# A change to a kernel

A Trainium2 kernel in raw Bass. Each change is traced through the code before it is run; then its result is given, and at the end why.

## The inputs

The reference program's inputs, by name, type and shape:

~~~text
L0_attn_x: float32 [4, 1024, 128]
L0_attn_log_A_diag: float32 [128, 16]
L0_attn_B_w: float32 [16, 128]
L0_attn_C_w: float32 [128, 16]
L0_attn_D_vec: float32 [128]
L0_ffn_ln1_w: float32 [128]
L0_ffn_ln1_b: float32 [128]
L0_ffn_ln2_w: float32 [128]
L0_ffn_ln2_b: float32 [128]
L0_ffn_conv_w: float32 [128, 1, 3]
L0_ffn_attn_w: float32 [128, 384]
L0_ffn_proj_w: float32 [128, 128]
L0_ffn_router_w: float32 [128, 4]
L0_ffn_expert_wv: float32 [4, 128, 1024]
L0_ffn_expert_proj: float32 [4, 512, 128]
~~~

## The kernel

This version passes the check below. Parts that the changes do not touch are left out, as marked.

~~~python
from contextlib import ExitStack
import numpy as np
import concourse.bass as bass
from concourse import mybir
F32 = mybir.dt.float32
BF16 = mybir.dt.bfloat16
U32 = mybir.dt.uint32
ALU = mybir.AluOpType
ACT = mybir.ActivationFunctionType
AX_X = mybir.AxisListType.X
P = 128
NB = 4
T = 1024
D = 128
S = 16
CH = 8
G = D * S // P
# ... lines 18 to 20 left out
KT = T // P
NE = 4
DFF = 512
FT = DFF // P
EPS = 1e-5
# ... lines 26 to 31 stand in the diff
SCALE = float(1.0 / np.sqrt(np.float32(HD)))
VC = 9
VW = 32
C_IDENT, C_MASKQ, C_MASKK = 0, P, 2 * P
C_COS, C_SIN = 3 * P, 3 * P + T
C_DS = C_SIN + T
C_DD = C_DS + S
C_PU = C_DD + 8
C_PI = C_PU + 1
C_CM = C_PI + CH
C_ONE = C_CM + CH
C_LOW = C_ONE + P
C_K = C_LOW + P
# ... lines 45 to 51 stand in the diff
    c[:, C_IDENT:C_IDENT + P] = np.eye(P)
    c[:, C_MASKQ:C_MASKQ + P] = np.where(n[None, :] > n[:, None], MASKED, 0.0)
    c[:, C_MASKK:C_MASKK + P] = np.where(n[:, None] > n[None, :], MASKED, 0.0)
    inv = (1.0 / 10000.0 ** (np.arange(0, HD, 2, dtype=np.float32) / HD)).astype(np.float32)
    freq = np.arange(T, dtype=np.float32)[None, :] * inv[:, None]
    d = n % HD
    c[:, C_COS:C_COS + T] = np.cos(freq)[d % (HD // 2)]
    c[:, C_SIN:C_SIN + T] = np.sin(freq)[d % (HD // 2)] * np.where(d < HD // 2, -1, 1)[:, None]
    c[:, C_DS:C_DS + S] = (n % S)[:, None] == np.arange(S)[None, :]
    c[:, C_DD:C_DD + 8] = (n // S)[:, None] == np.arange(8)[None, :]
    j = n // S
    r = np.arange(CH)
    c[:, C_PU] = -(CH - 1 - j)
    c[:, C_PI:C_PI + CH] = -np.maximum(r[None, :] - j[:, None], 0)
    c[:, C_CM:C_CM + CH] = r[None, :] >= j[:, None]
    c[:, C_ONE:C_ONE + P] = 1.0
    c[:, C_LOW:C_LOW + P] = n[:, None] < n[None, :]
    c[:, C_K:C_K + NB * KT] = P * np.arange(NB * KT)
# ... lines 70 to 75 stand in the diff
        self.eng, self.sem, self.base, self.n = eng, sem, 0, 0
    def done(self, ins):
        ins.then_inc(self.sem, 1)
        self.n += 1
    def sync(self):
        self.eng.wait_ge(self.sem, self.base + self.n)
    def link(self, ins):
        self.done(ins)
        self.sync()
# ... lines 85 to 103 left out
def place(n, heads, i):
    at = heads.index(i)
    per = 4 if n == 128 else 2 if n == 256 else 1
    return at // per, (at % per) * n
def layer_kernel(nc, const, x, log_a, b_w, c_w, d_vec, ln1_w, ln1_b, ln2_w, ln2_b, conv_w,
                 attn_w, proj_w, router_w, expert_wv, expert_proj, out):
    ctx = ExitStack()
    with ctx:
        def sb(name, shape, dt=F32):
            return ctx.enter_context(nc.sbuf_tensor(name, shape, dt))
        def sem(name):
            return ctx.enter_context(nc.semaphore(name))
        cst = sb("cst", [P, C_COS])
        small = sb("small", [P, C_ALL - C_DS])
        def con(at, n):
            return small[:, at - C_DS:at - C_DS + n]
# ... lines 120 to 122 left out
        mask_k = sb("mask_k", [P, P], BF16)
        w_qkv = sb("w_qkv", [P, 3 * D])
        w_rot = sb("w_rot", [P, 2 * D])
        w_proj = sb("w_proj", [P, D])
        w_router = sb("w_router", [P, NE])
        vecs = sb("vecs", [P, 8])
        x1 = sb("x1", [P, NB, CH, D])
        v_all = sb("v_all", [P, NB, KT, NH, VC])
        o_all = sb("o_all", [P, NB, KT, D])
# ... lines 132 to 138 stand in the diff
                self.at = region
            def __call__(self, name, shape, dt=F32):
                size = int(np.prod(shape[1:])) * (2 if dt == BF16 else 4)
                t = nc.alloc_sbuf_tensor_at(name, shape, dt, offset=self.at)
                self.at += -(-size // 64) * 64
                assert self.at <= nc.sbuf_usable_end, (name, self.at)
                return t
        ra = Region()
        cos = ra("cos", [P, T])
# ... lines 148 to 194 left out
        m_part = [rb(f"m_part{j}", [32, P], BF16) for j in range(3)]
        rden = [rb(f"rden{n}", [P, 4, 4]) for n in range(2)]
        w_exp = rb("w_exp", [P, NE, WE])
        rc = Region()
# ... lines 199 to 205 stand in the diff
        hvc = [rc(f"hvc{u}", [P, 4, CH]) for u in range(2)]
        scc = [rc(f"scc{u}", [P, 4, CH]) for u in range(2)]
        lmax = [rc(f"lmax{u}", [P, CH]) for u in range(2)]
        pick = [rc(f"pick{u}", [P, CH, NE]) for u in range(2)]
        left = [rc(f"left{u}", [P, CH]) for u in range(2)]
        rowc = [rc(f"rowc{u}", [P, NE]) for u in range(2)]
        incl = [rc(f"incl{u}", [P, CH, NE]) for u in range(2)]
        offs = [rc(f"offs{u}", [P, NE]) for u in range(2)]
        rank = [rc(f"rank{u}", [P, CH]) for u in range(2)]
        count = rc("count", [P, NE])
        zero8 = rc("zero8", [P, CH])
# ... lines 217 to 222 stand in the diff
        jump_e = rc("jump_e", [P, NE])
        past = rc("past", [P, TILES, NE])
        past_j = rc("past_j", [P, TILES, NE])
# ... lines 226 to 245 stand in the diff
        s_weights = sem("weights_loaded")
        s_experts = sem("experts_loaded")
        s_set_act = sem("setup_act")
        s_set_dve = sem("setup_dve")
# ... lines 250 to 295 left out
        s_on = sem("half_normalised")
# ... lines 297 to 301 left out
        s_acc = [sem(f"acc_started{u}") for u in range(2)]
        s_varc = [sem(f"variance2_ready{u}") for u in range(2)]
        s_sdc = [sem(f"deviation2_ready{u}") for u in range(2)]
        s_zz = [sem(f"zz_ready{u}") for u in range(2)]
# ... lines 306 to 310 left out
        s_rp = [sem(f"ranks_ready{u}") for u in range(2)]
        s_dest = [sem(f"rows_chosen{u}") for u in range(2)]
        s_scat = [sem(f"tokens_scattered{u}") for u in range(2)]
        s_zfree = [sem(f"zz_free{u}") for u in range(2)]
# ... lines 315 to 332 stand in the diff
        block = ctx.enter_context(nc.Block())
        VC_CREDIT = ROPE_CREDIT = CAST3_CREDIT = 1
        STORED_CREDIT = 16
        MR_CREDIT, EX_CREDIT, PV_CREDIT, OC_CREDIT, OT_CREDIT = 2, 2, 4, 1, 2
        OTR_CREDIT, OUT_CREDIT, ZFREE_CREDIT, PK_CREDIT = 1, 16, 1, 1
        NMU, NEU = len(MAXU), len(EXPU)
        STAGE = 16 * 13
        MROW = 16 * 3
        HALF0 = sum(1 for e in EXPU if e[0] == 0)
        def tile_turn(k, slot):
            if isinstance(k, int):
                return 16 * (k // 4 + 1)
            return 4 * (k - slot) + 16
        @block.sync
        def _(sp):
            for dst, src in (
                (cst[:, :], const[:, 0:C_COS]), (small[:, :], const[:, C_DS:C_ALL]),
# ... lines 350 to 353 left out
            ):
                sp.dma_start(dst, src).then_inc(s_params, 16)
            for u in range(2):
                sp.dma_start(xt[u][:, :, :], x_v[u]).then_inc(s_x[u], 16)
            for dst, src in (
                (w_qkv[:, :], attn_w), (cos[:, :], const[:, C_COS:C_COS + T]),
                (sin[:, :], const[:, C_SIN:C_SIN + T]),
                (w_proj[:, :], proj_w), (w_router[:, :], router_w),
                (vecs[:, 0:1], ln1_w.rearrange("(d o) -> d o", o=1)),
                (vecs[:, 1:2], ln1_b.rearrange("(d o) -> d o", o=1)),
                (vecs[:, 2:3], ln2_w.rearrange("(d o) -> d o", o=1)),
                (vecs[:, 3:4], ln2_b.rearrange("(d o) -> d o", o=1)),
                (vecs[:, 4:7], conv_w.rearrange("c o k -> c (o k)")),
            ):
                sp.dma_start(dst, src).then_inc(s_weights, 16)
# ... lines 369 to 379 stand in the diff
                        for j, s, credit in ((0, s_cast1, 0), (1, s_cast2, 0), (2, s_cast3, CAST3_CREDIT)):
                            sp.wait_ge(s[k], 2 * i + u + 1 + credit)
                            dst = dram[2 * i + u].rearrange("h j d t -> j h d t")[j]
                            sp.dma_start(dst, part[k][j][:, :]
                                         ).then_inc(s_stored[k], 16)
            for k in range(2):
                sp.wait_ge(s_stored[k], 16 * 3 * NB + STORED_CREDIT)
            sp.wait_ge(s_clear, 2)
            def stage(b, g):
                q_g = q_parts[b].rearrange("h j d t -> (j d) h t")[:, 4 * g:4 * g + 4, :]
                k_g = k_parts[b].rearrange("h j d t -> (j d) h t")[:, 4 * g:4 * g + 4, :]
                for i in range(3):
                    sp.dma_start(qs[g][24 * i:24 * i + 24, :, :], q_g).then_inc(s_stage[g], 16)
                    for j in range(3):
                        at = 24 * i + 8 * j
                        sp.dma_start(ks[g][at:at + 8, :, :], k_g[8 * i:8 * i + 8]).then_inc(s_stage[g], 16)
                sp.dma_start(qs[g][96:99, :, :], zero3[:, :].unsqueeze(1).broadcast_to([3, 4, T])
                             ).then_inc(s_stage[g], 16)
            def max_rows(n, g):
                sp.wait_ge(s_mp, n + 1)
                for j in range(3):
                    sp.dma_start(qs[g][96 + j:97 + j, :, :], m_part[j][:, :]).then_inc(s_mrow, 16)
            for g in range(HG):
                stage(0, g)
                if g == 1:
                    for e in range(NE):
                        sp.dma_start(w_exp[:, e, 0:2 * DFF], expert_wv[e]).then_inc(s_experts, 16)
# ... lines 407 to 409 left out
            for g in range(HG):
                if g >= 1:
                    max_rows(g - 1, g - 1)
                if g >= 2:
                    sp.wait_ge(s_es, NEU * (g - 1))
                    stage(1, g - 2)
            with sp.Fori(1, NB - 1) as b:
                for g in range(HG):
                    max_rows(4 * b + g - 1, (g + 3) % 4)
                    sp.wait_ge(s_es, NEU * (4 * b + g - 1))
                    stage(b + 1 if g >= 2 else b, (g + 2) % 4)
            for g in range(HG):
                n = 4 * (NB - 1) + g
                max_rows(n - 1, (g + 3) % 4)
                if g < 2:
# ... lines 425 to 431 stand in the diff
            sp.wait_ge(s_tail, 16 * NE)
# ... lines 433 to 456 stand in the diff
        def _(pe):
            mm = nc.tensor.matmul
            def tp(out_, in_, k=P):
                return nc.tensor.transpose(out_, in_, ident[0:k, 0:k])
            pe.sem_inc(s_mr, MR_CREDIT)
            pe.sem_inc(s_ex, EX_CREDIT)
            for u in range(2):
                pe.sem_inc(s_vc[u], VC_CREDIT)
                pe.sem_inc(s_rope[u], ROPE_CREDIT)
            pe.sem_inc(s_oc, OC_CREDIT)
            for u in range(2):
                pe.sem_inc(s_rp[u], PK_CREDIT)
            pe.wait_ge(s_params, 16 * 8)
            tp(ps[:, 0, 0:S], bw_s[:, :], S).then_inc(s_set_pe, 1)
# ... lines 471 to 474 left out
            tp(ps[:, 2, G:2 * G], cw_g[:, :], G).then_inc(s_set_pe, 1)
# ... lines 476 to 558 left out
            def exp_unit(n, g, idx):
# ... lines 560 to 565 left out
                for h in heads:
                    bank, col = place(nq, heads, h)
                    first = col == 0
# ... lines 569 to 589 left out
            def turn_max(n, par):
                pe.wait_ge(s_mg, n + 1)
                tp(ps[0:32, MISC, 0:P], mx[par][:, :, :].rearrange("p h t -> p (h t)")).then_inc(s_mt, 1)
# ... lines 593 to 597 left out
            def step(mn, mb, mg, en, eg, first_exp=False, last_exp=False):
# ... lines 599 to 605 left out
                for k in range(NEU):
# ... lines 607 to 610 left out
                    if k == 2 and not first_exp:
                        pe.wait_ge(s_on, 2 * en - 1)
                        turn_out(en - 1, 1)
                    if k == 5:
                        if not first_exp:
                            pe.wait_ge(s_on, 2 * en)
# ... lines 617 to 643 left out
            pe.wait_ge(s_on, 2 * 4 * NB - 1)
            turn_out(4 * NB - 1, 1)
            pe.wait_ge(s_on, 2 * 4 * NB)
            pe.wait_ge(s_experts, 16 * 2 * NE)
            with pe.Fori(0, 2) as i:
                for u in range(2):
                    pe.wait_ge(s_oin[u], i + 1)
                    for t in range(KT):
                        last = tp(ps[:, 4 * u + t // 4, (t % 4) * P:(t % 4 + 1) * P], o_in[u][:, t, :])
                    last.then_inc(s_otr[u], 1)
                for u in range(2):
                    pe.wait_ge(s_oca[u], i + 1)
                    for r in range(CH):
                        last = mm(ps[:, 4 * u + 2 + r // 4, (r % 4) * P:(r % 4 + 1) * P],
                                  ocT[u][:, :, r], w_proj[:, :], start=(r % 4 == 0), stop=True,
                                  skip_group_check=True)
                    last.then_inc(s_pj[u], 1)
# ... lines 661 to 667 stand in the diff
                    for r in range(CH):
                        last = mm(ps[:, 4 * u + 2, r * NE:(r + 1) * NE], h2T[u][:, r, :], w_router[:, :],
                                  start=(r == 0), stop=True, skip_group_check=True)
                    last.then_inc(s_lg[u], 1)
                for u in range(2):
                    pe.wait_ge(s_rc[u], i + 1)
                    mm(ps[:, 4 * u + 3, 0:NE], con(C_LOW, P), rowc[u][:, :], start=True, stop=True,
                       skip_group_check=True)
                    mm(ps[:, 4 * u + 3, NE:2 * NE], con(C_ONE, P), rowc[u][:, :], start=False, stop=True,
# ... lines 677 to 719 stand in the diff
        def _(act):
            A = nc.scalar.activation
            for k in range(2):
                act.sem_inc(s_stored[k], STORED_CREDIT)
            act.sem_inc(s_pv, PV_CREDIT)
            act.sem_inc(s_ot, OT_CREDIT)
            act.wait_ge(s_params, 16 * 8)
            A(lg_d[:, :], lg_d[:, :], ACT.Exp)
            A(lg_g[:, :], lg_g[:, :], ACT.Exp).then_inc(s_set_act, 1)
            act.wait_ge(s_set_dve, 2)
            A(pu[:, :], aT[:, :], ACT.Exp, scale=small[:, C_PU - C_DS:C_PU - C_DS + 1])
            for r in range(CH):
                at = C_PI - C_DS + r
# ... lines 733 to 737 left out
            with act.Fori(0, 2) as i:
                for u in range(2):
                    act.wait_ge(s_xtr[u], i + 1)
                    A(xT[u][:, 0:4, :], ps[:, 4 * u, :].rearrange("p (r c) -> p r c", c=P),
                      ACT.Copy).then_inc(s_xTa[u], 1)
                for m in range(2):
                    for u in range(2):
                        act.wait_ge(s_var[u], 2 * i + m + 1)
                        src = mv[u][:, :, 1] if m == 0 else sc[u][:, 3, :]
                        A(sc[u][:, 4 * m, :], src, ACT.Sqrt, bias=eps_t[:, 0:1]).then_inc(s_sd[u], 1)
# ... lines 748 to 755 left out
                for k in range(2):
                    for u in range(2):
# ... lines 758 to 760 left out
                        A(part[k][0][:, :], tq[k][:, :], ACT.Copy).then_inc(s_cast1[k], 1)
                        act.wait_ge(s_rest1[k], m + 1)
                        A(part[k][1][:, :], tr[k][:, :], ACT.Copy).then_inc(s_cast2[k], 1)
# ... lines 764 to 769 left out
            def negate_max(n, first=False):
# ... lines 771 to 773 left out
                A(m_neg[:, :], ps[0:32, 5, 0:P], ACT.Copy, scale=-1.0).then_inc(s_mn, 1)
            def copy_out(n, half):
# ... lines 776 to 778 left out
                A(oT[half][:, :], ps[:, 4, :], ACT.Copy).then_inc(s_oc, 1)
            def exps(n, max_n):
                for k, (half, j, q0, nq, heads) in enumerate(EXPU):
# ... lines 782 to 785 left out
                    if nq == 384:
                        src = ps[:, pair:pair + 2, 0:nq]
                        dst = pT[k % 4][:, 0:w].rearrange("p (h q) -> p h q", h=2)
                    else:
                        src = banks(pair, 2)[:, 0:w]
                        dst = pT[k % 4][:, 0:w]
                    A(dst, src, ACT.Exp, scale=SCALE).then_inc(s_ex, 1)
# ... lines 793 to 805 left out
            with act.Fori(0, 2) as i:
                for u in range(2):
                    act.wait_ge(s_otr[u], i + 1 + OTR_CREDIT)
                    A(ocT[u][:, :, :].rearrange("c p r -> c (p r)"), banks(4 * u, 2), ACT.Copy
                      ).then_inc(s_oca[u], 1)
                for u in range(2):
                    act.wait_ge(s_varc[u], i + 1)
                    A(scc[u][:, 0, :], mvc[u][:, :, 1], ACT.Sqrt, bias=eps_t[:, 0:1]).then_inc(s_sdc[u], 1)
                for u in range(2):
                    act.wait_ge(s_zt[u], i + 1)
                    A(h2T[u][:, :, :].rearrange("c r p -> c (r p)"), banks(4 * u, 2), ACT.Identity,
                      scale=vecs[:, 2:3], bias=vecs[:, 3:4]).then_inc(s_h2[u], 1)
            def turned(k, s2, first=False):
# ... lines 819 to 846 stand in the diff
                    A(scc[u][:, 0, :], mvc[u][:, :, 1], ACT.Sqrt, bias=eps_t[:, 0:1]).then_inc(s_sdc[u], 1)
        @block.vector
        def _(dve):
            V = nc.vector
            chain = Chain(dve, s_dve)
            for k in range(2):
                dve.sem_inc(s_cast3[k], CAST3_CREDIT)
            def merge_halves(to, stats, tmp):
# ... lines 855 to 857 left out
                chain.link(V.tensor_tensor(tmp[:, 2, :], v0, v1, ALU.add))
                V.tensor_scalar(to[:, :, 0], tmp[:, 0, :], 0.5, None, ALU.mult)
                chain.link(V.scalar_tensor_tensor(out=tmp[:, 3, :], in0=tmp[:, 1, :], scalar=0.25,
                                                  in1=tmp[:, 1, :], op0=ALU.mult, op1=ALU.mult))
                return V.scalar_tensor_tensor(out=to[:, :, 1], in0=tmp[:, 2, :], scalar=1.0 / D,
                                              in1=tmp[:, 3, :], op0=ALU.mult, op1=ALU.add)
            V.memset(eps_t[:, :], EPS)
            V.memset(b_pad[:, :], 0.0)
            for u in range(2):
                V.memset(hT[u][:, 0:2], 0.0)
            V.memset(zero3[:, :], 0.0)
            V.memset(zrow[:, :], 0.0).then_inc(s_zrow, 1)
            dve.wait_ge(s_params, 16 * 8)
            V.tensor_copy(ident_b[:, :], ident)
            V.tensor_copy(mask_q[:, :], cst[:, C_MASKQ:C_MASKQ + P])
            V.tensor_copy(mask_k[:, :], cst[:, C_MASKK:C_MASKK + P])
            V.tensor_scalar(diag_d[:, :], ident, dv[:, 0:1], None, ALU.mult)
            V.tensor_copy(c_rep[:, :, :], cw_d[:, :].unsqueeze(1).broadcast_to([P, CH, S]))
            dve.wait_ge(s_set_act, 1)
            V.tensor_scalar(a_rep[:, :, :], lg_d[:, :].unsqueeze(1).broadcast_to([P, CH, S]),
                            RATE_MAX, None, ALU.min)
            chain.link(V.tensor_scalar(lg_g[:, :], lg_g[:, :], RATE_MAX, None, ALU.min))
            V.tensor_tensor(diag_d[:, :], diag_d[:, :], ident, ALU.add).then_inc(s_set_dve, 1)
# ... lines 881 to 896 left out
            for r in range(CH):
                at = C_CM - C_DS + r
# ... lines 899 to 905 left out
            with dve.Fori(0, 2) as i:
# ... lines 907 to 938 left out
                for u in range(2):
                    dve.wait_ge(s_hT[u], i + 1)
                    for k in range(3):
                        if k == 0:
                            ins = V.tensor_scalar(hc[u][:, :], hT[u][:, 0:T], vecs[:, 4:5], None, ALU.mult)
                        else:
                            ins = V.scalar_tensor_tensor(out=hc[u][:, :], in0=hT[u][:, k:T + k],
# ... lines 946 to 960 left out
            for k in range(2):
                dve.wait_ge(s_stored[k], 16 * 3 * NB + STORED_CREDIT)
# ... lines 963 to 982 left out
            def normalise(n, b, eg, half):
# ... lines 984 to 988 left out
                V.tensor_tensor(dst, o[:, :, :, 0:HD], rden[half][:, :, :].unsqueeze(3).broadcast_to([P, 4, 4, HD]),
                                ALU.mult).then_inc(s_on, 1)
# ... lines 991 to 1010 left out
            with dve.Fori(1, NB) as b:
# ... lines 1012 to 1015 left out
                assert chain.n == B_CHAIN, chain.n
            chain.base, chain.n = base + B_CHAIN * (NB - 1), 0
            step(None, None, 4 * NB - 2, NB - 1, 2, NB - 1)
            step(None, None, 4 * NB - 1, NB - 1, 3, NB - 1)
            normalise(4 * NB - 1, NB - 1, 3, 1)
            def moments(u, src):
                for r in range(CH):
# ... lines 1023 to 1038 stand in the diff
            with dve.Fori(0, 2) as i:
                chain.base, chain.n = base + C_CHAIN * i, 0
                for u in range(2):
                    dve.wait_ge(s_pj[u], i + 1)
                    V.tensor_tensor(x2[u][:, :, :], x1[:, 2 * i + u, :, :],
                                    banks(4 * u + 2, 2).rearrange("p (r d) -> p r d", d=D), ALU.add
                                    ).then_inc(s_x2[u], 1)
                for u in range(2):
# ... lines 1047 to 1053 stand in the diff
                    pk = pick[u]
                    chain.link(V.tensor_reduce(lmax[u][:, :], lg, AX_X, ALU.max))
                    chain.link(V.tensor_tensor(pk[:, :, :], lg, lmax[u][:, :].unsqueeze(2).broadcast_to([P, CH, NE]),
                                               ALU.is_ge))
                    chain.link(V.tensor_scalar(left[u][:, :], pk[:, :, 0], -1.0, 1.0, ALU.mult, ALU.add))
                    for e in range(1, NE):
                        chain.link(V.tensor_tensor(pk[:, :, e], pk[:, :, e], left[u][:, :], ALU.mult))
                        if e < NE - 1:
                            chain.link(V.tensor_tensor(left[u][:, :], left[u][:, :], pk[:, :, e], ALU.subtract))
# ... lines 1063 to 1067 left out
                for u in range(2):
                    dve.wait_ge(s_rp[u], i + 1 + PK_CREDIT)
# ... lines 1070 to 1087 left out
            for e in range(1, NE):
                chain.link(V.tensor_tensor(cum_e[:, e:e + 1], cum_e[:, e:e + 1], cum_e[:, e - 1:e], ALU.add))
            V.tensor_scalar(jump_e[:, :], tiles_e[:, :], -float(P), float(REGION), ALU.mult, ALU.add)
            chain.link(V.tensor_tensor(past[:, :, :], con(C_TI, TILES).unsqueeze(2).broadcast_to([P, TILES, NE]),
                                       cum_e[:, :].unsqueeze(1).broadcast_to([P, TILES, NE]), ALU.is_ge))
            chain.link(V.tensor_tensor(past_j[:, :, :], past[:, :, :],
                                       jump_e[:, :].unsqueeze(1).broadcast_to([P, TILES, NE]), ALU.mult))
            V.tensor_reduce(tile_f[:, 0, :], past[:, :, :], AX_X, ALU.add)
            chain.link(V.tensor_reduce(tile_f[:, 1, :], past_j[:, :, :], AX_X, ALU.add))
# ... lines 1097 to 1125 stand in the diff
            F_CHAIN = 8
            base = chain.base + chain.n
# ... lines 1128 to 1141 stand in the diff
            G_ = nc.gpsimd
            for u in range(2):
                pool.sem_inc(s_otr[u], OTR_CREDIT)
                pool.sem_inc(s_out[u], OUT_CREDIT)
                pool.sem_inc(s_zfree[u], ZFREE_CREDIT)
            G_.memset(ones[:, :], 1.0).then_inc(s_pool, 1)
            G_.memset(v_all[:, :, :, :, :].rearrange("p b t h c -> p (b t h c)"), 1.0).then_inc(s_pool, 1)
            pool.wait_ge(s_weights, 16 * 10)
            for k in range(2):
                w = w_qkv[:, k * D:(k + 1) * D].rearrange("c (h a d) -> c h a d", a=2, d=HD // 2)
                r = w_rot[:, k * D:(k + 1) * D].rearrange("c (h a d) -> c h a d", a=2, d=HD // 2)
                G_.tensor_copy(r[:, :, 0, :], w[:, :, 1, :])
                G_.tensor_copy(r[:, :, 1, :], w[:, :, 0, :])
            pool.wait_ge(s_set_act, 2)
            G_.tensor_copy(decay[:, :, :], ph[:, CH - 1, :].unsqueeze(2).broadcast_to([P, G, P])
                           ).then_inc(s_pool, 1)
            pool.wait_ge(s_pool, 3)
            G_.memset(decay[:, :, 0:1], 0.0).then_inc(s_set_pool, 1)
            with pool.Fori(0, 2) as i:
# ... lines 1161 to 1165 left out
                for k in range(2):
                    for u in range(2):
                        m = 2 * i + u
                        pool.wait_ge(s_rope[u], 2 * i + k + 1 + ROPE_CREDIT)
                        G_.tensor_tensor(tq[k][:, :], tq[k][:, :], tr[k][:, :], ALU.add).then_inc(s_sum[k], 1)
# ... lines 1171 to 1178 left out
            for k in range(2):
                pool.wait_ge(s_stored[k], 16 * 3 * NB + STORED_CREDIT)
# ... lines 1181 to 1185 left out
            G_.memset(vs[1][:, :, :, :].rearrange("p t h c -> p (t h c)"), 0.0).then_inc(s_clear, 1)
# ... lines 1187 to 1191 left out
            def max_parts(n, first=False):
# ... lines 1193 to 1195 left out
                G_.tensor_tensor(m_part[0][:, :], m_neg[:, :], ones[:, :], ALU.mult).then_inc(s_mpc, 1)
                pool.wait_ge(s_mpc, 3 * n + 1)
                G_.tensor_tensor(m_res[:, :], m_neg[:, :], m_part[0][:, :], ALU.subtract).then_inc(s_mpc, 1)
                pool.wait_ge(s_mpc, 3 * n + 2)
                G_.tensor_tensor(m_part[1][:, :], m_res[:, :], ones[:, :], ALU.mult).then_inc(s_mpc, 1)
                pool.wait_ge(s_mpc, 3 * n + 3)
                G_.tensor_tensor(m_part[2][:, :], m_res[:, :], m_part[1][:, :], ALU.subtract).then_inc(s_mp, 1)
# ... lines 1203 to 1215 left out
            with pool.Fori(0, 2) as i:
                for u in range(2):
                    pool.wait_ge(s_otr[u], i + OTR_CREDIT)
                    pool.wait_ge(s_on, 2 * 4 * NB)
                    G_.tensor_copy(o_in[u][:, :, :], o_all[:, 2 * i + u, :, :]).then_inc(s_oin[u], 1)
                for u in range(2):
                    pool.wait_ge(s_x2[u], i + 1)
                    pool.wait_ge(s_on, 2 * 4 * NB)
                    G_.tensor_tensor(x1[:, 2 * i + u, :, :], x1[:, 2 * i + u, :, :], x2[u][:, :, :], ALU.add
                                     ).then_inc(s_acc[u], 1)
                for u in range(2):
                    pool.wait_ge(s_on, 2 * 4 * NB)
                    pool.wait_ge(s_dest[u], i + 1)
                    for r in range(CH):
                        G_.indirect_dma_start(
                            out=h_sorted, out_offset=bass.IndirectOffsetOnAxis(ap=dest_now[u][:, r:r + 1], axis=0),
                            in_=zz[u][:, r, :], in_offset=None).then_inc(s_scat[u], 16)
                for u in range(2):
                    pool.wait_ge(s_scat[u], 16 * CH * (i + 1))
                    pool.sem_inc(s_zfree[u], 1)
# ... lines 1236 to 1265 stand in the diff
_OUTS = [((NB, T, D), "float32")]
def kernel(**inputs):
    import numpy as _np
    import concourse.bacc as _bacc
    from concourse import mybir as _mybir
# ... lines 1271 to 1283 left out
~~~

## The check

Each version is built for the chip and then run in the instruction-level simulator with its race detector on. The run must end, and the outputs must be finite and agree with the reference within bounds. A version can fail by a data race, a semaphore race, a deadlock, NaN or inf, wrong values, a read of memory that it has not written, or a refusal by the build. The simulator fills memory that was never written with NaN and refuses most reads of bytes that still belong to an earlier tile.

## Change 1, to the kernel above

~~~diff
--- before.py
+++ after.py
@@ -26,6 +26,7 @@
 TILES = NB * KT + NE
 REGION = NB * T + P
 ROWS = NE * REGION + NE * P
+DI = D + 1
 WE = 2 * DFF + FT * D
 MASKED = -1e30
 RATE_MAX = 1e4
@@ -45,7 +46,9 @@
 C_TI = C_K + NB * KT
 C_ER = C_TI + TILES
 C_P = C_ER + NE
-C_ALL = C_P + 1
+C_ID = C_P + 1
+C_IDZ = C_ID + NB * CH
+C_ALL = C_IDZ + 2 * NE
 def constants():
     c = np.zeros((P, C_ALL), np.float32)
     n = np.arange(P)
@@ -70,6 +73,9 @@
     c[:, C_TI:C_TI + TILES] = np.arange(TILES)
     c[:, C_ER:C_ER + NE] = REGION * np.arange(NE) - 1
     c[:, C_P] = n
+    c[:, C_ID:C_ID + NB * CH] = (np.arange(NB)[None, :, None] * T + CH * n[:, None, None]
+                                 + np.arange(CH)[None, None, :]).reshape(P, NB * CH)
+    c[:, C_IDZ:C_IDZ + 2 * NE] = NB * T + n[:, None] + P * np.arange(2 * NE)[None, :]
     return c
 class Chain:
     def __init__(self, eng, sem):
@@ -132,7 +138,6 @@
         eps_t = sb("eps_t", [P, 1])
         ones = sb("ones", [32, P])
         zero3 = sb("zero3", [3, T], BF16)
-        zrow = sb("zrow", [P, D])
         region = nc.sbuf_base + 64 - nc.sbuf_base % 64
         class Region:
             def __init__(self):
@@ -199,7 +204,7 @@
         o_in = [rc(f"o_in{u}", [P, KT, D]) for u in range(2)]
         ocT = [rc(f"ocT{u}", [P, P, CH]) for u in range(2)]
         x2 = [rc(f"x2{u}", [P, CH, D]) for u in range(2)]
-        zz = [rc(f"zz{u}", [P, CH, D]) for u in range(2)]
+        zz = [rc(f"zz{u}", [P, CH, DI]) for u in range(2)]
         h2T = [rc(f"h2T{u}", [P, CH, P]) for u in range(2)]
         stc = [rc(f"stc{u}", [P, CH, 6]) for u in range(2)]
         mvc = [rc(f"mvc{u}", [P, CH, 2]) for u in range(2)]
@@ -217,6 +222,7 @@
         dest = rc("dest", [P, NB, CH], U32)
         dest_now = [rc(f"dest_now{u}", [P, CH], U32) for u in range(2)]
         tail = rc("tail", [P, NE], U32)
+        zrow = rc("zrow", [P, 2 * NE, DI])
         above = rc("above", [P, NE, NB * KT])
         tiles_e = rc("tiles_e", [P, NE])
         cum_e = rc("cum_e", [P, NE])
@@ -226,20 +232,22 @@
         tile_f = rc("tile_f", [P, 2, TILES])
         tile_expert = rc("tile_expert", [P, TILES], U32)
         tile_row = rc("tile_row", [P, TILES], U32)
-        h_row = [rc(f"h_row{k}", [P, D]) for k in range(4)]
+        h_row = [rc(f"h_row{k}", [P, DI]) for k in range(4)]
         hT_t = [rc(f"hT_t{k}", [P, P]) for k in range(2)]
-        w_st = [rc(f"w_st{k}", [P, WE]) for k in range(2)]
-        gate = [rc(f"gate{k}", [P, FT, P]) for k in range(2)]
-        act_v = [rc(f"act_v{k}", [P, FT, P]) for k in range(2)]
+        gate = [rc(f"gate{k}", [P, DFF]) for k in range(2)]
+        act_v = [rc(f"act_v{k}", [P, DFF]) for k in range(2)]
+        act_T = [rc(f"act_T{k}", [P, FT, P]) for k in range(2)]
         y_row = [rc(f"y_row{k}", [P, D]) for k in range(4)]
+        y_id = [rc(f"y_id{k}", [P, 1], U32) for k in range(4)]
+        yg = [rc(f"yg{u}", [P, CH, D]) for u in range(2)]
         assert rc.at <= rb.at - 4 * NE * WE
         ps = ctx.enter_context(nc.psum_tensor("ps", [P, 8, 512], F32))
         def banks(a, n):
             return ps[:, a:a + n, :].rearrange("p a c -> p (a c)")
         q_parts = nc.dram_tensor("q_parts", (NB, NH, 3, HD, T), BF16, kind="Internal").ap()
         k_parts = nc.dram_tensor("k_parts", (NB, NH, 3, HD, T), BF16, kind="Internal").ap()
-        h_sorted = nc.dram_tensor("h_sorted", (ROWS, D), F32, kind="Internal").ap()
-        y_sorted = nc.dram_tensor("y_sorted", (ROWS, D), F32, kind="Internal").ap()
+        h_sorted = nc.dram_tensor("h_sorted", (ROWS, DI), F32, kind="Internal").ap()
+        y_rows = nc.dram_tensor("y_rows", (NB * T + 2 * NE * P, D), F32, kind="Internal").ap()
         x_v = x.rearrange("b (p r) d -> b p r d", r=CH)
         out_v = out.rearrange("b (p r) d -> b p r d", r=CH)
         s_params = sem("params_loaded")
@@ -315,18 +323,20 @@
         s_plan = sem("tiles_planned")
         s_tail = sem("tails_cleared")
         s_zrow = sem("zeros_ready")
+        s_id = sem("token_numbers_kept")
+        s_aT = sem("activations_transposed")
+        s_aTc = sem("activations_turned")
         s_zero = sem("spare_rows_cleared")
         s_hrow = [sem(f"tokens_loaded{k}") for k in range(4)]
         s_tT = sem("tokens_transposed")
         s_hTt = sem("tokens_turned")
-        s_wst = sem("expert_weights_copied")
         s_gv = sem("gate_value_ready")
         s_sg = sem("gate_silu_ready")
         s_av = sem("activations_ready")
         s_yy = sem("expert_out_ready")
         s_yr = sem("expert_out_copied")
         s_yst = [sem(f"expert_out_stored{k}") for k in range(4)]
-        s_yg = [sem(f"expert_out_gathered{u}") for u in range(2)]
+        s_yg = [sem(f"expert_out_loaded{u}") for u in range(2)]
         s_fin = [sem(f"sum_ready{u}") for u in range(2)]
         s_res = [sem(f"result_ready{u}") for u in range(2)]
         s_out = [sem(f"result_stored{u}") for u in range(2)]
@@ -369,11 +379,6 @@
             for u in range(2):
                 sp.wait_ge(s_xtr[u], 1)
                 sp.dma_start(xt[u][:, :, :], x_v[2 + u]).then_inc(s_x[u], 16)
-            sp.wait_ge(s_zrow, 1)
-            sp.dma_start(h_sorted[NE * REGION:ROWS, :].rearrange("(k p) d -> p k d", p=P),
-                         zrow[:, :].unsqueeze(1).broadcast_to([P, NE, D])).then_inc(s_zero, 16)
-            sp.dma_start(y_sorted.rearrange("(k p) d -> p k d", p=P),
-                         zrow[:, :].unsqueeze(1).broadcast_to([P, ROWS // P, D])).then_inc(s_zero, 16)
             with sp.Fori(0, 2) as i:
                 for k, dram in ((0, q_parts), (1, k_parts)):
                     for u in range(2):
@@ -425,7 +430,10 @@
                     sp.wait_ge(s_es, NEU * (n - 1))
                     stage(NB - 1, g + 2)
             max_rows(4 * NB - 1, 3)
-            sp.wait_ge(s_zero, 16 * 2)
+            sp.wait_ge(s_zrow, 1)
+            sp.dma_start(h_sorted[NE * REGION:ROWS, :].rearrange("(e p) d -> p e d", p=P),
+                         zrow[:, NE:2 * NE, :]).then_inc(s_zero, 16)
+            sp.wait_ge(s_zero, 16)
             sp.wait_ge(s_plan, 1)
             for u in range(2):
                 sp.wait_ge(s_scat[u], 16 * 2 * CH)
@@ -433,24 +441,27 @@
             def load_tile(k, slot, wait=True):
                 if wait:
                     sp.wait_ge(s_tT, k - 3)
+                    sp.wait_ge(s_id, k - 3)
                 row = sp.value_load(tile_row[0:1, bass.ds(k, 1)], min_val=0, max_val=ROWS - P)
                 sp.dma_start(h_row[slot][:, :], h_sorted[bass.ds(row, P), :]).then_inc(s_hrow[slot], 16)
-            def store_tile(k, slot):
-                sp.wait_ge(s_yr, k + 1)
-                row = sp.value_load(tile_row[0:1, bass.ds(k, 1)], min_val=0, max_val=ROWS - P)
-                sp.dma_start(y_sorted[bass.ds(row, P), :], y_row[slot][:, :]).then_inc(s_yst[slot], 16)
             for k in range(4):
                 load_tile(k, k, wait=False)
-            with sp.Fori(0, TILES // 4 - 1) as m:
+            with sp.Fori(1, TILES // 4) as m:
                 for j in range(4):
-                    load_tile(4 * m + 4 + j, j)
-                    store_tile(4 * m + j, j)
-            for j in range(4):
-                store_tile(TILES - 4 + j, j)
+                    load_tile(4 * m + j, j)
+            for k in range(4):
+                sp.wait_ge(s_yst[k], tile_turn(TILES - 4 + k, k))
+            for i in range(2):
+                for u in range(2):
+                    b = 2 * i + u
+                    if i > 0:
+                        sp.wait_ge(s_fin[u], i)
+                    sp.dma_start(yg[u][:, :, :], y_rows[b * T:(b + 1) * T, :].rearrange("(p r) d -> p r d", r=CH)
+                                 ).then_inc(s_yg[u], 16)
             with sp.Fori(0, 2) as i:
                 for u in range(2):
                     sp.wait_ge(s_res[u], i + 1)
-                    sp.dma_start(out_v[2 * i + u], zz[u][:, :, :]).then_inc(s_out[u], 16)
+                    sp.dma_start(out_v[2 * i + u], zz[u][:, :, 0:D]).then_inc(s_out[u], 16)
             for u in range(2):
                 sp.wait_ge(s_out[u], 32 + OUT_CREDIT)
         @block.tensor
@@ -661,7 +672,7 @@
                 for u in range(2):
                     pe.wait_ge(s_zz[u], i + 1)
                     for r in range(CH):
-                        last = tp(ps[:, 4 * u + r // 4, (r % 4) * P:(r % 4 + 1) * P], zz[u][:, r, :])
+                        last = tp(ps[:, 4 * u + r // 4, (r % 4) * P:(r % 4 + 1) * P], zz[u][:, r, 0:D])
                     last.then_inc(s_zt[u], 1)
                 for u in range(2):
                     pe.wait_ge(s_h2[u], i + 1)
@@ -677,43 +688,58 @@
                        skip_group_check=True).then_inc(s_rp[u], 1)
             for u in range(2):
                 pe.wait_ge(s_dest[u], 2)
-            def turn_tile(k, s4, s2):
+            HBANK, YBANK = 6, 7
+            def expert(k):
+                return pe.value_load(tile_expert[0:1, bass.ds(k, 1)], min_val=0, max_val=NE - 1)
+            def turn_tile(k, s4):
                 pe.wait_ge(s_hrow[s4], tile_turn(k, s4))
-                tp(ps[:, 4 + s2, 0:P], h_row[s4][:, :]).then_inc(s_tT, 1)
+                if not isinstance(k, int) or k > 0:
+                    pe.wait_ge(s_hTt, k)
+                tp(ps[:, HBANK, 0:P], h_row[s4][:, 0:D]).then_inc(s_tT, 1)
             def up(k, s2, first=False):
+                e = expert(k)
                 pe.wait_ge(s_hTt, k + 1)
-                pe.wait_ge(s_wst, k + 1)
                 if not first:
                     pe.wait_ge(s_av, k - 1)
                 for v in range(2):
-                    for f in range(FT):
-                        last = mm(ps[:, 2 * s2 + v, f * P:(f + 1) * P], w_st[s2][:, v * DFF + f * P:v * DFF + (f + 1) * P],
-                                  hT_t[s2][:, :], start=(f == 0), stop=True, skip_group_check=True)
-                    last.then_inc(s_gv, 1)
-            def down(k, s2, first=False):
+                    mm(ps[:, 2 * s2 + v, :], hT_t[s2][:, :], w_exp[:, e, v * DFF:(v + 1) * DFF],
+                       start=True, stop=True).then_inc(s_gv, 1)
+            def turn_activations(k, s2, first=False):
                 pe.wait_ge(s_av, k + 1)
                 if not first:
-                    pe.wait_ge(s_yr, k - 1)
+                    pe.wait_ge(s_aTc, k - 1)
                 for f in range(FT):
-                    last = mm(ps[:, 6 + s2, 0:D], act_v[s2][:, f, :], w_st[s2][:, 2 * DFF + f * D:2 * DFF + (f + 1) * D],
+                    last = tp(ps[:, 4 + s2, f * P:(f + 1) * P], act_v[s2][:, f * P:(f + 1) * P])
+                last.then_inc(s_aT, 1)
+            def down(k, s2, first=False):
+                e = expert(k)
+                pe.wait_ge(s_aTc, k + 1)
+                if not first:
+                    pe.wait_ge(s_yr, k)
+                for f in range(FT):
+                    at = 2 * DFF + f * D
+                    last = mm(ps[:, YBANK, 0:D], act_T[s2][:, f, :], w_exp[:, e, at:at + D],
                               start=(f == 0), stop=(f == FT - 1))
                 last.then_inc(s_yy, 1)
-            turn_tile(0, 0, 0)
-            up(0, 0, first=True)
-            turn_tile(1, 1, 1)
-            def work(k, j, start=2):
+            def work(k, j, start=4):
                 up(k, j % 2, first=(start < 2))
-                turn_tile(k + 1, (j + 1) % 4, (j + 1) % 2)
-                down(k - 1, (j + 1) % 2, first=(start < 3))
-            work(1, 1, 1)
-            work(2, 2, 2)
-            work(3, 3, 3)
+                if start > 0:
+                    turn_activations(k - 1, (j + 1) % 2, first=(start < 3))
+                turn_tile(k + 1, (j + 1) % 4)
+                if start > 1:
+                    down(k - 2, j % 2, first=(start < 3))
+            turn_tile(0, 0)
+            for k in range(4):
+                work(k, k, k)
             with pe.Fori(1, TILES // 4 - 1) as m:
                 for j in range(4):
-                    work(4 * m + j, j, 4)
+                    work(4 * m + j, j)
             for j in range(3):
-                work(TILES - 4 + j, j, 4)
+                work(TILES - 4 + j, j)
             up(TILES - 1, 1)
+            turn_activations(TILES - 2, 0)
+            down(TILES - 3, 1)
+            turn_activations(TILES - 1, 1)
             down(TILES - 2, 0)
             down(TILES - 1, 1)
         @block.scalar
@@ -819,28 +845,35 @@
                 act.wait_ge(s_tT, k + 1)
                 if not first:
                     act.wait_ge(s_gv, 2 * (k - 1))
-                A(hT_t[s2][:, :], ps[:, 4 + s2, 0:P], ACT.Identity, scale=vecs[:, 2:3], bias=vecs[:, 3:4]
+                A(hT_t[s2][:, :], ps[:, 6, 0:P], ACT.Identity, scale=vecs[:, 2:3], bias=vecs[:, 3:4]
                   ).then_inc(s_hTt, 1)
             def silu(k, s2, first=False):
                 act.wait_ge(s_gv, 2 * k + 1)
                 if not first:
                     act.wait_ge(s_av, k - 1)
-                A(gate[s2][:, :, :], ps[:, 2 * s2, :].rearrange("p (f t) -> p f t", t=P), ACT.Silu
-                  ).then_inc(s_sg, 1)
+                A(gate[s2][:, :], ps[:, 2 * s2, :], ACT.Silu).then_inc(s_sg, 1)
+            def activations_turned(k, s2, first=False):
+                act.wait_ge(s_aT, k + 1)
+                if not first:
+                    act.wait_ge(s_yy, k - 1)
+                A(act_T[s2][:, :, :].rearrange("p f t -> p (f t)"), ps[:, 4 + s2, :], ACT.Copy
+                  ).then_inc(s_aTc, 1)
+            def work(k, j, start=4):
+                silu(k, j % 2, first=(start < 2))
+                if start > 0:
+                    activations_turned(k - 1, (j + 1) % 2, first=(start < 3))
+                turned(k + 1, (j + 1) % 2, first=(start < 1))
             turned(0, 0, first=True)
-            silu(0, 0, first=True)
-            turned(1, 1, first=True)
-            for k in range(1, 4):
-                silu(k, k % 2, first=(k < 2))
-                turned(k + 1, (k + 1) % 2)
+            for k in range(4):
+                work(k, k, k)
             with act.Fori(1, TILES // 4 - 1) as m:
                 for j in range(4):
-                    silu(4 * m + j, j % 2)
-                    turned(4 * m + j + 1, (j + 1) % 2)
-            for k in range(TILES - 4, TILES):
-                silu(k, k % 2)
-                if k < TILES - 1:
-                    turned(k + 1, (k + 1) % 2)
+                    work(4 * m + j, j)
+            for j in range(3):
+                work(TILES - 4 + j, j)
+            silu(TILES - 1, 1)
+            activations_turned(TILES - 2, 0)
+            activations_turned(TILES - 1, 1)
             with act.Fori(0, 2) as i:
                 for u in range(2):
                     act.wait_ge(s_varc[u], 2 + i + 1)
@@ -1023,16 +1056,17 @@
                     last = V.bn_stats(stc[u][:, r, :], src[:, r, :])
                 chain.link(last)
                 merge_halves(mvc[u], stc[u], hvc[u]).then_inc(s_varc[u], 1)
-            def normal(u, src, count_, free, signal):
-                dve.wait_ge(s_sdc[u], count_)
-                dve.wait_ge(s_varc[u], count_)
+            def normal(u, src, turn, signal):
+                dve.wait_ge(s_sdc[u], turn)
+                dve.wait_ge(s_varc[u], turn)
                 chain.link(V.reciprocal(scc[u][:, 1, :], scc[u][:, 0, :]))
-                free()
                 for r in range(CH):
-                    last = V.tensor_scalar(zz[u][:, r, :], src[:, r, :], mvc[u][:, r, 0:1],
+                    last = V.tensor_scalar(zz[u][:, r, 0:D], src[:, r, :], mvc[u][:, r, 0:1],
                                            scc[u][:, 1, r:r + 1], ALU.subtract, ALU.mult)
                 last.then_inc(signal, 1)
             V.memset(zero8[:, :], 0.0)
+            V.memset(zrow[:, :, 0:D], 0.0)
+            V.tensor_copy(zrow[:, :, D:DI].bitcast(U32), con(C_IDZ, 2 * NE).unsqueeze(2)).then_inc(s_zrow, 1)
             chain.link(V.memset(count[:, :], 0.0))
             C_CHAIN = 36
             base = chain.base + chain.n
@@ -1047,7 +1081,10 @@
                     dve.wait_ge(s_x2[u], i + 1)
                     moments(u, x2[u])
                 for u in range(2):
-                    normal(u, x2[u], i + 1, lambda: dve.wait_ge(s_zfree[u], i + ZFREE_CREDIT), s_zz[u])
+                    dve.wait_ge(s_zfree[u], i + ZFREE_CREDIT)
+                    V.tensor_copy(zz[u][:, :, D:DI].bitcast(U32), con(C_ID, NB * CH).rearrange(
+                        "p (b r o) -> p b r o", r=CH, o=1)[:, 2 * i + u, :, :])
+                    normal(u, x2[u], i + 1, s_zz[u])
                 for u in range(2):
                     dve.wait_ge(s_lg[u], i + 1)
                     lg = ps[:, 4 * u + 2, 0:CH * NE].rearrange("p (r e) -> p r e", e=NE)
@@ -1097,29 +1134,34 @@
             V.tensor_scalar(tile_expert[:, :], tile_f[:, 0, :], float(NE - 1), None, ALU.min)
             V.scalar_tensor_tensor(out=tile_row[:, :], in0=con(C_TI, TILES), scalar=float(P), in1=tile_f[:, 1, :],
                                    op0=ALU.mult, op1=ALU.add).then_inc(s_plan, 1)
-            def weigh_values(k, s2):
+            def weigh_values(k, s2, first=False):
                 dve.wait_ge(s_gv, 2 * k + 2)
                 dve.wait_ge(s_sg, k + 1)
-                V.tensor_tensor(act_v[s2][:, :, :], ps[:, 2 * s2 + 1, :].rearrange("p (f t) -> p f t", t=P),
-                                gate[s2][:, :, :], ALU.mult).then_inc(s_av, 1)
+                if not first:
+                    dve.wait_ge(s_aT, k - 1)
+                V.tensor_tensor(act_v[s2][:, :], ps[:, 2 * s2 + 1, :], gate[s2][:, :], ALU.mult
+                                ).then_inc(s_av, 1)
+            def keep_numbers(k, s4, first=False):
+                dve.wait_ge(s_hrow[s4], tile_turn(k, s4))
+                if not first:
+                    dve.wait_ge(s_yst[s4], tile_turn(k, s4) - 16)
+                V.tensor_copy(y_id[s4][:, :], h_row[s4][:, D:DI].bitcast(U32)).then_inc(s_id, 1)
             def copy_y(k, s4, first=False):
                 dve.wait_ge(s_yy, k + 1)
                 if not first:
                     dve.wait_ge(s_yst[s4], tile_turn(k, s4) - 16)
-                V.tensor_copy(y_row[s4][:, :], ps[:, 6 + s4 % 2, 0:D]).then_inc(s_yr, 1)
-            weigh_values(0, 0)
-            for k in range(1, 4):
-                weigh_values(k, k % 2)
-                copy_y(k - 1, k - 1, first=True)
-            weigh_values(4, 0)
-            copy_y(3, 3, first=True)
-            for k in range(5, 8):
-                weigh_values(k, k % 2)
-                copy_y(k - 1, (k - 1) % 4)
+                V.tensor_copy(y_row[s4][:, :], ps[:, 7, 0:D]).then_inc(s_yr, 1)
+            for k in range(8):
+                weigh_values(k, k % 2, first=(k < 2))
+                keep_numbers(k, k % 4, first=(k < 4))
+                if k > 1:
+                    copy_y(k - 2, (k - 2) % 4, first=(k - 2 < 4))
             with dve.Fori(2, TILES // 4) as m:
                 for j in range(4):
                     weigh_values(4 * m + j, j % 2)
-                    copy_y(4 * m + j - 1, (j + 3) % 4)
+                    keep_numbers(4 * m + j, j)
+                    copy_y(4 * m + j - 2, (j + 2) % 4)
+            copy_y(TILES - 2, 2)
             copy_y(TILES - 1, 3)
             for u in range(2):
                 dve.wait_ge(s_acc[u], 2)
@@ -1128,14 +1170,15 @@
             with dve.Fori(0, 2) as i:
                 chain.base, chain.n = base + F_CHAIN * i, 0
                 for u in range(2):
-                    dve.wait_ge(s_yg[u], 16 * CH * (i + 1))
-                    V.tensor_tensor(x2[u][:, :, :], x2[u][:, :, :], x1[:, 2 * i + u, :, :], ALU.add
+                    dve.wait_ge(s_yg[u], 16 * (i + 1))
+                    V.tensor_tensor(x2[u][:, :, :], yg[u][:, :, :], x1[:, 2 * i + u, :, :], ALU.add
                                     ).then_inc(s_fin[u], 1)
                 for u in range(2):
                     dve.wait_ge(s_fin[u], i + 1)
                     moments(u, x2[u])
                 for u in range(2):
-                    normal(u, x2[u], 2 + i + 1, lambda: dve.wait_ge(s_out[u], 16 * i + OUT_CREDIT), s_res[u])
+                    dve.wait_ge(s_out[u], 16 * i + OUT_CREDIT)
+                    normal(u, x2[u], 2 + i + 1, s_res[u])
                 assert chain.n == F_CHAIN, chain.n
         @block.gpsimd
         def _(pool):
@@ -1236,30 +1279,15 @@
             pool.wait_ge(s_plan, 1)
             for e in range(NE):
                 G_.indirect_dma_start(out=h_sorted, out_offset=bass.IndirectOffsetOnAxis(ap=tail[:, e:e + 1], axis=0),
-                                      in_=zrow[:, :], in_offset=None).then_inc(s_tail, 16)
-            def copy_weights(k, s2, first=False):
-                if not first:
-                    pool.wait_ge(s_yy, k - 1)
-                e = pool.value_load(tile_expert[0:1, bass.ds(k, 1)], min_val=0, max_val=NE - 1)
-                G_.tensor_copy(w_st[s2][:, :], w_exp[:, e, :]).then_inc(s_wst, 1)
-            for k in range(4):
-                copy_weights(k, k % 2, first=(k < 2))
-            with pool.Fori(1, TILES // 4) as m:
+                                      in_=zrow[:, e, :], in_offset=None).then_inc(s_tail, 16)
+            def scatter_tile(k, s4):
+                pool.wait_ge(s_yr, k + 1)
+                pool.wait_ge(s_on, 2 * 4 * NB)
+                G_.indirect_dma_start(out=y_rows, out_offset=bass.IndirectOffsetOnAxis(ap=y_id[s4][:, 0:1], axis=0),
+                                      in_=y_row[s4][:, :], in_offset=None).then_inc(s_yst[s4], 16)
+            with pool.Fori(0, TILES // 4) as m:
                 for j in range(4):
-                    copy_weights(4 * m + j, j % 2)
-            for k in range(4):
-                pool.wait_ge(s_yst[k], tile_turn(TILES - 4 + k, k))
-            for u in range(2):
-                pool.wait_ge(s_acc[u], 2)
-            for i in range(2):
-                for u in range(2):
-                    if i > 0:
-                        pool.wait_ge(s_res[u], i)
-                    for r in range(CH):
-                        G_.indirect_dma_start(
-                            out=x2[u][:, r, :], out_offset=None, in_=y_sorted,
-                            in_offset=bass.IndirectOffsetOnAxis(ap=dest[:, 2 * i + u, r:r + 1], axis=0)
-                        ).then_inc(s_yg[u], 16)
+                    scatter_tile(4 * m + j, j)
 _INS = ["L0_attn_x", "L0_attn_log_A_diag", "L0_attn_B_w", "L0_attn_C_w", "L0_attn_D_vec", "L0_ffn_ln1_w",
         "L0_ffn_ln1_b", "L0_ffn_ln2_w", "L0_ffn_ln2_b", "L0_ffn_conv_w", "L0_ffn_attn_w", "L0_ffn_proj_w",
         "L0_ffn_router_w", "L0_ffn_expert_wv", "L0_ffn_expert_proj"]
~~~

### Trace

1. The diff in order.
- Constants: `DI` = 129. `C_ID` (32 columns) and `C_IDZ` (8 columns) enlarge `small` by 160 B.
- Buffers: `zrow` moves from `sb` into `rc` as [P,8,129]. `zz` and `h_row` widen to DI. `w_st` goes, while `act_T`, `y_id` and `yg` arrive. `gate` and `act_v` become [P,512].
- DRAM: `h_sorted` has 129 columns. `y_sorted` becomes `y_rows` with 5120 rows.
- Semaphores: `s_id`, `s_aT`, `s_aTc` are added and `s_wst` is removed.
- sync: the zero fills move late and lose the `y_sorted` part. `store_tile` goes, and plain `yg` loads replace the gathers.
- tensor: tokens become the stationary operand, `w_exp[:, e, ...]` the moving one. Banks are 0-3 (up), 4-5 (activation transpose), 6 (tokens), 7 (down).
- scalar: `activations_turned` is added.
- vector: id copies, `keep_numbers`, and a copy lag of 2.
- gpsimd: `scatter_tile` replaces the weight copies and gathers.

2. Sizes. TILES = 36, REGION = 4224, ROWS = 17408. In `rc`: `zz` +128 B, `zrow` +4160, `h_row` +256, `act_T` +4096, `y_id` +256, `yg` +8192, `w_st` -12288, a net +4800 B. The printed `rc` total is 41088 (five big pairs) + 2304 (small ones through `zero8`) + 7040 (`dest` through `tile_row`) + 26112 (`h_row` through `yg`) = 76544 B. The limit `rb.at - 4*NE*WE` lies in lines left out. The uses of `qs` and `ks` as four [.,4,1024] bf16 tensors each suggest 65536 B before `pT`, `vs` and `oT`, so the assert probably holds, but it cannot be closed.

3. Does early writing of `zrow` in the overlay hit live attention data? The vector engine writes it after `normalise(4*NB-1, ..., 3, 1)`. That last half needs PE's final output transpose, which follows the last scores, exps and PV matmuls. Their inputs `qs`, `ks`, `vs` and the `m_part` DMAs were waited on by PE. `w_exp`, still possibly loading, sits above the asserted limit. The readers are sync after `s_zrow` and pool after `s_plan`, a later vector instruction. No live reader is left.

4. Ids. Row (p, r) of batch b gets b*1024 + 8p + r, matching `"b (p r) d"` in the output view. `zz[..., D:DI].bitcast(U32)` is [P,8,1] and its source is [P,8,1]. Values up to 5119 are exact through fp32 compute. The copy follows the `s_zfree` wait, so the previous scatter has read the column. The scatter waits on `s_dest`, far later on the same engine. Chain links are unchanged: `normal` still has one, so 36 and 8 stand.

5. Could tile rows lack an id? Each expert region holds its tokens and then 128 tail rows from `zrow[:, e, :]` with ids 4096 + 128e + p. Spare tiles read the block written from `zrow[:, NE:2*NE, :]`, ids 4608..5119. At least 32 real tiles leave at most 4 spares, which fit. All ids within one scatter are distinct, as the Trainium skill's DMA page demands for indirect scatters, and no row is targeted twice across tiles. Rows 0..4095 of `y_rows` are all written.

6. Does `value_load` of `tile_expert` on PE precede the plan? The waits for `s_plan` in pool no longer cover this read directly. PE runs `turn_tile(0, 0)` first, waiting `s_hrow[0] >= 16`; sync issues that load only after `sp.wait_ge(s_plan, 1)`. Thus the plan is complete. Weights are covered by `pe.wait_ge(s_experts, 16 * 2 * NE)`.

7. Matmul shapes. Up: `hT_t` [c, token] with moving [c, 512] gives [token, 512] fp32, exactly one bank. Transposes turn four [token,128] blocks into `act_T[:, f, :]`. Down: [ff, token] against [ff, 128] summed over f into bank 7. The mathematics equals the previous version. Moving size 512 is within the skill's TensorE limit. Register-addressed PE operands have no printed precedent; no skill rule against them is stated.

8. PSUM slots. `up(k)` waits `s_av >= k-1`, so tile k-2's product is done, and that product waited on its silu. `turn_activations(k)` waits `s_aTc >= k-1`, freeing bank 4+s2. `turn_tile(k)` waits `s_hTt >= k`, so bank 6 has been read for tile k-1. `down(k)` waits `s_yr >= k`, so bank 7 has been read for k-1. At phase entry, PE's waits `s_h2` cover banks 4-5 and `s_dest >= 2` covers the vector reads of banks 2, 3, 6, 7. No bank is shared by two engines.

9. SBUF slots. `hT_t`: `turned(k)` waits `s_gv >= 2(k-1)`, both uses by k-2. `gate`: `s_av >= k-1`. `act_v`: `s_aT >= k-1`. `act_T`: `s_yy >= k-1`. `h_row`: the load waits both `s_tT` and `s_id >= k-3`, so tile k-4 is finished by both readers. `y_id` and `y_row` wait `s_yst`: for k = 4, `tile_turn` - 16 = 16; for 4m+j-2 at m = 2, j = 0, tile 6 slot 2 gives 4*4+16-16 = 16, one scatter from tile 2. Correct.

10. Deadlock on first trips. PE: `up(0)`, `turn_tile(1)`; `up(1)`, activations 0, `turn_tile(2)`; `up(2)`, activations 1, `turn_tile(3)`, `down(0)`. Scalar: `turned(0)`, silu 0, `turned(1)`, silu 1, activations 0, `turned(2)`. Vector `copy_y(0)` comes at k = 2 after weigh 2, needing only `up(2)` and silu 2. `keep_numbers(4)` needs scatter 0, hence `copy_y(0)`, two iterations earlier. Each wait looks backward.

11. Middle, k = 20. PE `down(18)` needs `s_aTc >= 19` (scalar work 19) and `s_yr >= 18` (copy 17 at vector iteration 19, after `down(17)` in PE work 19). Vector weigh 20 needs `s_aT >= 19`: activations 18 in PE work 19. No cycle.

12. Last trips. PE loops k = 4..31, then 32..34, `up(35)`, activations 34, `down(33)`, activations 35, `down(34)`, `down(35)`. Scalar ends with silu 35, activations 34 and 35. Vector loops through 35, copying up to 33, then copies 34 and 35. Pool scatters 0..35, nine per slot, 144 in `s_yst`; sync waits `tile_turn(32+k, k)` = 144. Counts match.

13. Ending. The removed pool wait on `s_acc` also stands in vector: `dve.wait_ge(s_acc[u], 2)`, so `x2` may be overwritten. `yg[u]` is reloaded after `s_fin[u] >= 1`. `s_yg` counts 16 then 32, with the second load issued only after the first was consumed. Removed `s_res` gather waits protected `x2`; now its writer and readers are on vector in order. `zz` is rewritten under `s_out`, and sync stores `0:D`.

14. Weighing. No race, shortage of increments or layout error follows from the printed lines. The riskiest new access is PE's `tile_expert` load and indexed weights, closed by the `s_hrow` wait behind `s_plan`. Remaining doubt is the `rc` assert and the build's acceptance of register-addressed PE operands. The forecast is a pass.

Verdict before the run: it passes the check (chance of passing: 80 in 100).

### Result

The version read memory that it had not written, or went out of bounds.

~~~text
RuntimeError: Attempt to read data for sbuf tensor zrow_171 (id: 144) accessed memory that's potentially conflicting with
  - ks1_110 (line 147, 
~~~

## Trying a fix

The message, cut after its first conflict, reports a read of `zrow_171` (id 144) meeting bytes of `ks1_110`, allocated at line 147. The change moved `zrow` into the `rc` overlay but left the setup line `V.memset(zrow[:, :], 0.0).then_inc(s_zrow, 1)`. So `s_zrow` is 1 before attention, and staging later fills `ks1` over those bytes. After `max_rows(4 * NB - 1, 3)`, sync's `s_zrow` wait for 1 passes without the new tail writes, and its DMA reads `zrow[:, NE:2 * NE, :]` too early. A repair can make the first increment follow the final zeros and ids. Deleting the setup memset does this and also removes its write into the overlay; waiting for 2 would leave that write. No other printed line signals `s_zrow` early.

~~~diff
--- before.py
+++ after.py
@@ -900,5 +900,4 @@
                 V.memset(hT[u][:, 0:2], 0.0)
             V.memset(zero3[:, :], 0.0)
-            V.memset(zrow[:, :], 0.0).then_inc(s_zrow, 1)
             dve.wait_ge(s_params, 16 * 8)
             V.tensor_copy(ident_b[:, :], ident)
~~~

The only increment left is on the id copy, after the new memset on the same engine, so sync's wait covers both writes. `zero3` stays ordered: scalar waits `s_set_dve` before the casts that sync awaits. The vector engine reaches the id copy without needing sync's spare-row DMA, so no cycle appears. Space is unchanged. The later expert path has not been shown to run, and register-addressed weights or a left-out line may hide a second fault. Chance of passing: 84 in 100.

The patched version failed with a data race.

~~~text
RaceCondition: Single-core race (core 0)
WRITE(x21_138) without proper synchronization with prior op READ(x21_138) which is DVE instruction #1241, but this WRITE is only synchronized with DVE instructions through #1240.
Prior Instruction I-8034 : DVE TensorScalarPtr wait:S[dve_step]>=R[DVE_tmp_8031] out=[dt.float32@zz1_140_set:[[1032, 128], [1, 128]]] in=[dt.float32@x21_138_set:[[1024, 128], [1, 128]], dt.float32@mvc1_146_set:[[16, 128], [1, 1]], dt.float32@scc1_150_set+8:[[32, 128], [1, 1]]] op0=AluOpType.subtract reverse0=False op1=AluOpType.mult reverse1=False apply_transpose=False is_tensor_scalar_addr=False is_scalar_tensor_tensor=False is_tensor_tensor_scan=False negate_second_output=False 
[cut]
~~~

### A second try, on top of the first

The stale-`zrow` fault is gone, and a race that it hid now shows. The cut message names a write to `x21_138` (`x2[1]`) after its read by I-8034, vector instruction #1241, the first `normal` write of `zz1_140` for `u` = 1. In the final vector loop, trip 0's reciprocal link covers work through #1240, but the eight reads after it only signal `s_res[1]`. Trip 1 then writes `x2[1]` after `s_yg[1]` reaches 32. The old gathers waited `s_res` first; the change makes sync wait `s_fin`, signalled before those reads. Step 13's reliance on vector order is wrong here. For `u` = 0, the next reciprocal link covers the reads. The second load can again follow `s_res[u]`, which also covers the read of `yg`.

~~~diff
--- before.py
+++ after.py
@@ -456,5 +456,5 @@
                     b = 2 * i + u
                     if i > 0:
-                        sp.wait_ge(s_fin[u], i)
+                        sp.wait_ge(s_res[u], i)
                     sp.dma_start(yg[u][:, :, :], y_rows[b * T:(b + 1) * T, :].rearrange("(p r) d -> p r d", r=CH)
                                  ).then_inc(s_yg[u], 16)
~~~

The second `s_yg` completion now follows the last `normal` read of trip 0, so the next `x2` write is ordered. No cycle arises: both first loads are issued before either wait, and trip 0 of vector needs only the credit on `s_out`. The second increment of `s_res` needs the second load and the first store, so it follows both sync waits for 1. Counts and space stay the same; wrong values at the end remain possible. Chance of passing: 90 in 100.

The patched version passed the check.

The pass confirms both patches together; the patched version was not run on a chip. The last patch cures the second fault and gives up the overlap of the second `yg` loads with trip 0's `moments` and with its `normal` of the same `u`. For `u` = 0 that wait is more order than needed. The forecast's "needs only the credit on `s_out`" is false: `normal` also waits `dve.wait_ge(s_sdc[u], turn)`, and the loop waits `s_yg[u]`.

## Why change 1 failed

The check refuses most reads of bytes that still belong to another tensor. Before the change, `zrow` had its own `sb` bytes, so the setup signal stayed true for as long as anyone read them.

The second rule comes from the race message: a vector write needs a semaphore path from an earlier vector read of the same bytes, or an explicit drain between the two. Before the change, `pool.wait_ge(s_res[u], i)` ahead of the second gathers gave that path.

A chip would be harmed (not run). The wait orders nothing there either, so key bytes can reach the spare rows of `h_sorted`, id column included. If the left-out lines that fill `tiles_e` round each expert's tile count up, at most 35 of 36 tiles are real, and then at least one spare tile scatters by those ids. This concerns the first fault; nothing shown says that a chip would meet the second.

The trace in hindsight. Step 3 went wrong. It asked only whether the late write hits live attention data, then listed "The readers are sync after `s_zrow`" and closed with "No live reader is left." It assumed that `s_zrow` had one increment, though no hunk removes the setup one.

The same stale line also writes the overlay during setup, a place no step visited; step 1 recorded the move of `zrow` without its existing writer. Step 5 rests on the spare block holding ids 4608..5119, which fails once sync copies early.

Step 13 went wrong too. It named the removed `s_res` waits and dismissed them with "now its writer and readers are on vector in order", which is not enough for the race detector. The patched version puts that wait back, on sync. Step 8's "No bank is shared by two engines" is false as written: tensor writes bank 6 and scalar reads it, and the waits keep the two apart. Step 10's "needing only `up(2)` and silu 2" is false too: `weigh_values(2, ...)` also waits `s_aT` for 1, and `copy_y(0, ...)` waits `s_yy` for 1; both waits are met. Neither slip caused a failure. Step 14's "No race, shortage of increments or layout error" looked for too few increments, never for one too many. The 4800 B growth in step 2 recounts correctly, and the space doubt there was not the cause.

To carry over. When a buffer moves into an overlaid region and gets a new, later initialisation, list every remaining write of it and every increment of its ready semaphore, unchanged lines included. An old increment can satisfy the reader's wait while the bytes hold another tensor. When a wait is removed or weakened, find the semaphore path or explicit drain that now orders each reuse it protected; program order on the vector engine is not such a path for the race detector.
